# A change to a kernel

A Trainium2 kernel in raw Bass. Each change is traced through the code before it is run; then its result is given, and at the end why.

## The inputs

From the reference program:

~~~python
kernel_name = 'mk_conv_attn_hybrid_d2_conv_nhwc512_r4_12e8d4'
~~~

The reference program's inputs, by name, type and shape:

~~~text
x: float32 [8, 16, 16, 128]
L0_conv_Wf: float32 [128, 16]
L0_conv_bf: float32 [16]
L0_conv_Wg: float32 [128, 16]
L0_conv_bg: float32 [16]
L0_conv_Wh: float32 [128, 16]
L0_conv_bh: float32 [16]
L0_conv_Wv: float32 [16, 128]
L0_conv_bv: float32 [128]
L0_conv_gamma: float32 []
L1_attn_v: float32 [128, 1]
L1_attn_W1: float32 [128, 128]
L1_attn_W2: float32 [128, 128]
L1_attn_W3: float32 [128, 128]
L1_ffn_Wr: float32 [8, 128]
L1_ffn_br: float32 [8]
L1_ffn_W1: float32 [8, 128, 256]
L1_ffn_b1: float32 [8, 256]
L1_ffn_W2: float32 [8, 256, 128]
L1_ffn_b2: float32 [8, 128]
~~~

## The kernel

This version passes the check below.

~~~python
from contextlib import ExitStack
import numpy as np
import concourse.bass as bass
from concourse import mybir
F32 = mybir.dt.float32
BF16 = mybir.dt.bfloat16
F16 = mybir.dt.float16
I32 = mybir.dt.int32
U32 = mybir.dt.uint32
ALU = mybir.AluOpType
ACT = mybir.ActivationFunctionType
AX_X = mybir.AxisListType.X
P = 128
B = 8
S = 256
D = 128
DH = 16
WIN = 5
OLD = WIN - 1
HALF = S // P
TS = 16
TILES = S // TS
E = 8
HID = 256
HH = HID // P
UNITS = E * HH
LEAD = 7
ACC_LAG = 11
W5 = WIN * B
W4 = OLD * B
HCOLS = (S + WIN) * B
STG = (TS + WIN) * B
B2_STEP = 14
EPS = 1e-5
WS = 64.0
NODES = 64
NODE_H = (np.log(22.0) - np.log(1e-8)) / (NODES - 1)
def node_constants():
    a = np.exp(np.log(1e-8) + NODE_H * np.arange(NODES)).astype(np.float32)
    h = np.float32(NODE_H)
    return a, h, float(np.sum(float(h) * np.tanh(a.astype(np.float64))))
def shape_constants():
    a, h, _ = node_constants()
    c = np.zeros((P, 2 * P + 1 + E + W4), np.float32)
    c[:, 0:P] = np.eye(P)
    c[0:NODES, P:2 * P] = h * np.float32(WS)
    c[NODES, P:2 * P] = 1.0
    c[0:NODES, 2 * P] = a / 2
    c[:, 2 * P + 1:2 * P + 1 + E] = np.arange(E)
    for j in range(OLD):
        c[:, 2 * P + 1 + E + j * B:2 * P + 1 + E + (j + 1) * B] = -np.log(OLD - j) * WS
    return c
def build(nc, x, Wf, bf, Wg, bg, Wh, bh, Wv, bv, gamma, v, W1, W2, W3, Wr, br, F1, b1, F2, b2, consts, out):
    K0 = node_constants()[2]
    x_tok_dram = x.rearrange("b h w c -> b (h w) c").rearrange("b (u p) c -> p (b u) c", p=P)
    out_dram = out.rearrange("b h w c -> b (h w) c")
    with ExitStack() as ctx:
        def sb(name, shape, dt=F32):
            return ctx.enter_context(nc.sbuf_tensor(name, shape, dt))
        def pair(name, shape, dt=F32):
            return [sb(f"{name}{i}", shape, dt) for i in range(2)]
        def sem(name):
            return ctx.enter_context(nc.semaphore(name))
        bank = [ctx.enter_context(nc.psum_tensor(f"bank{i}", [P, 512], F32)) for i in range(8)]
        cst = sb("cst", [P, 2 * P + 1 + E + W4])
        ident = cst[:, 0:P]
        fold_w = cst[:, P:2 * P]
        half_nodes = cst[0:NODES, 2 * P:2 * P + 1]
        iota8 = cst[:, 2 * P + 1:2 * P + 1 + E]
        g_init = cst[:, 2 * P + 1 + E:]
        w1 = sb("w1", [P, D])
        w2 = sb("w2", [P, D])
        w3 = sb("w3", [P, D])
        w13 = sb("w13", [P, D])
        vcol = sb("vcol", [P, 1])
        vrep = sb("vrep", [P, P])
        def parts(name, n):
            return [sb(f"{name}_{i}", [P, n], F16) for i in range(2)]
        w2p, w3p, w13p, vp, nvp, wrp = (parts(n, P if n != "wrp" else E) for n in ("w2p", "w3p", "w13p", "vp", "nvp", "wrp"))
        f1p = parts("f1p", E * HID)
        f1s = sb("f1s", [P, E * HID])
        wfg = sb("wfg", [P, 48])
        wh = sb("wh", [P, DH])
        bfg = sb("bfg", [48, 1])
        bhc = sb("bhc", [DH, 1])
        gam = sb("gam", [DH, 1])
        wv = sb("wv", [DH, P])
        bvc = sb("bvc", [P, 1])
        wr_rows = sb("wr_rows", [E, D])
        wrT = sb("wrT", [P, E])
        brb = sb("brb", [P, E])
        f1 = sb("f1", [P, E, HID])
        f2 = sb("f2", [P, UNITS, D])
        b1_rows = sb("b1_rows", [UNITS, P])
        b1T = sb("b1T", [P, UNITS])
        b2s = sb("b2s", [E, D])
        neghalf = sb("neghalf", [P, HALF])
        x_tok = sb("x_tok", [P, B * HALF, D])
        xT = sb("xT", [P, B, S])
        fT = sb("fT", [DH, B, S])
        gT = sb("gT", [DH, B, S])
        hh = sb("hh", [P, B * HALF, DH])
        nmax = pair("nmax", [P, HALF])
        esum = pair("esum", [P, HALF])
        rsum = pair("rsum", [P, HALF])
        prob = pair("prob", [P, HALF, S])
        probT = pair("probT", [P, HALF, S])
        ctxT = pair("ctxT", [DH, S])
        t1T = sb("t1T", [P, S, B])
        bst = pair("bst", [P, HALF, 6])
        bmv = pair("bmv", [P, HALF, 2])
        bve = pair("bve", [P, HALF])
        brs = pair("brs", [P, HALF])
        bnm = pair("bnm", [P, HALF])
        hn = pair("hn", [P, HALF, D])
        hT = sb("hT", [P, S + WIN, B])
        hp = [sb(f"hp{i}", [P, S + WIN, B], F16) for i in range(2)]
        hst = pair("hst", [P, STG])
        hpst = [pair(f"hpst{i}_", [P, STG], F16) for i in range(2)]
        Tf = pair("Tf", [P, W5])
        Tp = [pair(f"Tp{i}_", [P, W5], F16) for i in range(2)]
        th = pair("th", [P, W5, 2])
        GF = pair("GF", [P, W4])
        Z = pair("Z", [NODES, W4])
        DE = pair("DE", [P, W5, 2])
        CC = pair("CC", [P, W5 + B, 2])
        C16 = pair("C16", [P, B, 2], F16)
        R2 = pair("R2", [P, B], F16)
        yh = sb("yh", [P, B])
        ybuf = pair("ybuf", [P, TS, B])
        t2T = sb("t2T", [P, B, TS])
        acc = pair("acc", [P, D])
        mst = sb("mst", [P, 6])
        mmv = sb("mmv", [P, 2])
        mve = sb("mve", [P, 1])
        mrs = sb("mrs", [P, 1])
        xn = sb("xn", [P, D])
        xnT = [pair(f"xnT{i}_", [P, P], F16) for i in range(2)]
        lg = sb("lg", [P, E])
        top = sb("top", [P, 8])
        topi = sb("topi", [P, 8], U32)
        topf = sb("topf", [P, 8])
        mask0 = sb("mask0", [P, E])
        mask = sb("mask", [P, E])
        dl = sb("dl", [P, E])
        ul = sb("ul", [P, E])
        rl = sb("rl", [P, E])
        el = sb("el", [P, E])
        es = sb("es", [P, 1])
        ers = sb("ers", [P, 1])
        rprob = sb("rprob", [P, E])
        r2 = sb("r2", [P, E])
        comb = pair("comb", [P, E])
        combT = sb("combT", [E, P])
        hid = pair("hid", [P, P])
        psA = bank[0:2]
        psS = bank[2:4]
        psH = bank[4]
        psO = bank[5:7]
        psT = bank[7]
        def hidden(k, u):
            return (psA if k >= TILES and u % 2 else [psH] * 2)[0][:, 0:P]
        ld_cst, ld_w, ld_attn, ld_bias, ld_ffn = (sem(n) for n in ("ld_cst", "ld_w", "ld_attn", "ld_bias", "ld_ffn"))
        ld_x = [sem(f"ld_x{g}") for g in range(4)]
        prep = sem("prep")
        pads, init = sem("pads"), sem("init")
        xt_ps, xt_sb, xt_sb_act, fg_ps, f_sb, g_sb, hh_ps, hh_sb = (
            sem(n) for n in ("xt_ps", "xt_sb", "xt_sb_act", "fg_ps", "f_sb", "g_sb", "hh_ps", "hh_sb"))
        wt_ps, wt_sb = sem("wt_ps"), sem("wt_sb")
        sc_ps, mx_done, exp_done, rs_done, pn_done = (sem(n) for n in ("sc_ps", "mx_done", "exp_done", "rs_done", "pn_done"))
        pt_ps, pt_sb, cx_ps, cx_sb, o_ps, t1_done = (sem(n) for n in ("pt_ps", "pt_sb", "cx_ps", "cx_sb", "o_ps", "t1_done"))
        tk_ps, bst_done, bmv_done, bve_done, brs_done, bnm_done = (
            sem(n) for n in ("tk_ps", "bst_done", "bmv_done", "bve_done", "brs_done", "bnm_done"))
        hn_done, ht_ps, ht_done = sem("hn_done"), sem("ht_ps"), sem("ht_done")
        hst_loaded = sem("hst_loaded")
        hpst_loaded = [sem(f"hpst_loaded{i}") for i in range(2)]
        h1_done, h2_done = sem("h1_done"), sem("h2_done")
        split, fsplit = sem("split"), sem("fsplit")
        projected = sem("projected")
        t1_ready = sem("t1_ready")
        tf_ready = sem("tf_ready")
        t2_ready = sem("t2_ready")
        score_ready = sem("score_ready")
        th_ready = sem("th_ready")
        crit_ready = sem("crit_ready")
        z_ready = sem("z_ready")
        r1_ready = sem("r1_ready")
        r2_ready = sem("r2_ready")
        g_ready = sem("g_ready")
        f_ready = sem("f_ready")
        y_ready = sem("y_ready")
        yh_ready = sem("yh_ready")
        c_ready = sem("c_ready")
        d_ready = sem("d_ready")
        e_ready = sem("e_ready")
        t2_done, tok_ps, copied, stats, aggr, ve_done, rstd_done, xn_done, xn_ps, xnT_done, xnT2_done, lg_ps = (
            sem(n) for n in ("t2_done", "tok_ps", "copied", "stats", "aggr", "ve_done", "rstd_done", "xn_done",
                             "xn_ps", "xnT_done", "xnT2_done", "lg_ps"))
        lg_done, top_done, topi_done, topf_done, m0_done, mask_done, dl_done, ul_done, rl_done, r2_done, el_done = (
            sem(n) for n in ("lg_done", "top_done", "topi_done", "topf_done", "m0_done", "mask_done", "dl_done",
                             "ul_done", "rl_done", "r2_done", "el_done"))
        es_done, ers_done, comb_done, ct_ps, ct_done, b2_ps, b2_done = (
            sem(n) for n in ("es_done", "ers_done", "comb_done", "ct_ps", "ct_done", "b2_ps", "b2_done"))
        prob_done = sem("prob_done")
        up_ps, gelu_done = sem("up_ps"), sem("gelu_done")
        down_ps, acc_done = sem("down_ps"), sem("acc_done")
        stored = sem("stored")
        SPLITS = 4 * 2 + 2 + 2
        block = ctx.enter_context(nc.Block())
        def bc(ap, n=WIN):
            return ap.unsqueeze(1).to_broadcast([P, n, B])
        def in5(ap):
            return ap.rearrange("p (w b) -> p w b", b=B)
        def over_tiles(eng, tile):
            for k in range(2):
                tile(k, TS * k, TS, True)
            with eng.Fori(0, (TILES - 2) // 2) as p:
                base = p * (2 * TS)
                tile(2, base + 2 * TS, TS, True)
                tile(3, base + 3 * TS, TS, True)
            tile(TILES, TS * TILES, TS, False)
            tile(TILES + 1, TS * (TILES + 1), ACC_LAG, False)
        def experts_step(k, base, i, last):
            j, jb = k - 1, base - TS
            j2, jb2 = k - 2, base - 2 * TS
            has, has2 = j >= 0 and not last, j2 >= 0
            unit = expert = None
            if i >= LEAD and has:
                unit = (j % 2, jb, i - LEAD)
            if i < LEAD and has2:
                unit = (j2 % 2, jb2, i - LEAD + UNITS)
            if i >= ACC_LAG and (i - ACC_LAG) % 2 == 0 and has:
                expert = (j % 2, jb, (i - ACC_LAG) // 2)
            if i < ACC_LAG and (i - ACC_LAG) % 2 == 0 and has2 and (i + TS - ACC_LAG) // 2 < E:
                expert = (j2 % 2, jb2, (i + TS - ACC_LAG) // 2)
            return ((j % 2, jb) if has else None), unit, expert
        @block.sync
        def _(sp):
            sp.dma_start(cst[:, :], consts).then_inc(ld_cst, 16)
            for g in range(4):
                sp.dma_start(x_tok[:, 4 * g:4 * g + 4, :], x_tok_dram[:, 4 * g:4 * g + 4, :]).then_inc(ld_x[g], 16)
            for dst, src in ((w1[:, :], W1), (w2[:, :], W2), (w3[:, :], W3), (vcol[:, :], v)):
                sp.dma_start(dst, src).then_inc(ld_w, 16)
            sp.dma_start(brb[:, :], br.partition_broadcast(P)).then_inc(ld_ffn, 16)
            sp.dma_start(wr_rows[:, :], Wr).then_inc(ld_ffn, 16)
            sp.dma_start(b1_rows[:, :], b1.rearrange("e (u p) -> (e u) p", p=P)).then_inc(ld_ffn, 16)
            sp.dma_start(b2s[:, :], b2).then_inc(ld_ffn, 16)
            sp.dma_start(f1[:, :, :], F1.rearrange("e d h -> d e h")).then_inc(ld_ffn, 16)
            sp.dma_start(f2[:, :, :], F2.rearrange("e (u p) d -> p (e u) d", p=P)).then_inc(ld_ffn, 16)
            staged = [(hT, hst, hst_loaded)] + [(hp[i], hpst[i], hpst_loaded[i]) for i in range(2)]
            def load(m, base):
                for src, dst, done in staged:
                    flat = src[:, :, :].rearrange("p t b -> p (t b)")
                    sp.dma_start(dst[m % 2][:, :], flat[:, bass.ds(base * B, STG)]).then_inc(done, 16)
            def reload(m, base):
                sp.wait_ge(th_ready, base - TS + 1)
                load(m, base)
            def store(j, base):
                end = base + TS
                sp.wait_ge(acc_done, end)
                sp.wait_ge(b2_done, end)
                sp.dma_start(out_dram[:, bass.ds(base, TS), :], acc[j % 2][:, :]).then_inc(stored, 16)
            sp.wait_ge(ht_done, B)
            sp.wait_ge(pads, 3)
            sp.wait_ge(h2_done, B)
            load(2, 2 * TS)
            for _, _, done in staged:
                sp.wait_ge(done, 16)
            load(3, 3 * TS)
            with sp.Fori(0, (TILES - 4) // 2) as p:
                base = p * (2 * TS)
                for j in range(2):
                    store(j, base + j * TS)
                    reload(j, base + (j + 4) * TS)
            for j in range(TILES - 4, TILES):
                store(j, j * TS)
            sp.wait_ge(stored, (TILES + 1) * TS)
        @block.gpsimd
        def _(pool):
            for t in [hT] + hp:
                pool.memset(t[:, S:S + WIN, :], 0.0).then_inc(pads, 1)
            pool.memset(neghalf[:, :], -0.5).then_inc(pads, 1)
            pool.dma_start(bhc[:, :], bh.rearrange("(p o) -> p o", o=1)).then_inc(ld_bias, 16)
            pool.dma_start(bvc[:, :], bv.rearrange("(p o) -> p o", o=1)).then_inc(ld_bias, 16)
            pool.dma_start(gam[:, :], gamma.partition_broadcast(DH)).then_inc(ld_bias, 16)
            pool.memset(acc[1][:, :], 0.0).then_inc(stored, TS)
            pool.wait_ge(pads, 4)
            for b in range(B):
                pool.wait_ge(bve_done, b + 1)
                pool.tensor_tensor(brs[b % 2][:, :], bve[b % 2][:, :], neghalf[:, :], ALU.pow).then_inc(brs_done, 1)
            pool.tensor_scalar(f1s[:, :], f1[:, :, :].rearrange("p e h -> p (e h)"), WS, None, ALU.mult).then_inc(fsplit, 1)
            pool.wait_ge(fsplit, 1)
            pool.tensor_copy(f1p[0][:, :], f1s[:, :]).then_inc(fsplit, 1)
            pool.wait_ge(fsplit, 2)
            pool.tensor_tensor(f1p[1][:, :], f1s[:, :], f1p[0][:, :], ALU.subtract).then_inc(fsplit, 1)
            def tile(k, base, steps, chain):
                early, _, _ = experts_step(k, base, 0, k > TILES)
                if early:
                    par, jb = early
                    pool.wait_ge(y_ready, jb + TS)
                    t1 = t1T[:, :, :].rearrange("p t b -> p (t b)")[:, bass.ds(jb * B, TS * B)]
                    pool.tensor_tensor(t2T[:, :, :].rearrange("p b t -> p t b"), in5(t1), ybuf[par][:, :, :], ALU.add
                                       ).then_inc(t2_done, TS)
                    pool.wait_ge(ve_done, jb + TS)
                    pool.tensor_tensor(mrs[:, :], mve[:, :], neghalf[:, 0:1], ALU.pow).then_inc(rstd_done, TS)
                    pool.wait_ge(rstd_done, jb + TS)
                    pool.wait_ge(copied, jb + TS)
                    pool.tensor_scalar(xn[:, :], acc[par][:, :], mmv[:, 0:1], mrs[:, 0:1], ALU.subtract, ALU.mult
                                       ).then_inc(xn_done, TS)
                    pool.wait_ge(ers_done, jb + TS)
                    pool.tensor_scalar(rprob[:, :], el[:, :], ers[:, 0:1], None, ALU.mult).then_inc(prob_done, TS)
                    pool.wait_ge(mask_done, jb + TS)
                    pool.wait_ge(prob_done, jb + TS)
                    pool.tensor_tensor(comb[par][:, :], rprob[:, :], mask[:, :], ALU.mult).then_inc(comb_done, TS)
            over_tiles(pool, tile)
        @block.scalar
        def _(act):
            act.dma_start(wfg[:, 0:DH], Wf).then_inc(ld_attn, 16)
            act.dma_start(wfg[:, 32:32 + DH], Wg).then_inc(ld_attn, 16)
            act.dma_start(bfg[0:DH, :], bf.rearrange("(p o) -> p o", o=1)).then_inc(ld_attn, 16)
            act.dma_start(bfg[32:32 + DH, :], bg.rearrange("(p o) -> p o", o=1)).then_inc(ld_attn, 16)
            act.dma_start(wh[:, :], Wh).then_inc(ld_attn, 16)
            act.dma_start(wv[:, :], Wv).then_inc(ld_attn, 16)
            for g in (1, 3):
                act.wait_ge(xt_ps, g + 1)
                act.copy(xT[:, 2 * g:2 * g + 2, :].rearrange("p b s -> p (b s)"), bank[g][:, :]).then_inc(xt_sb_act, 1)
            def copy_g(c):
                act.wait_ge(ld_attn, 16 * 6)
                act.wait_ge(fg_ps, c + 1)
                act.activation(gT[:, 2 * c:2 * c + 2, :].rearrange("p b s -> p (b s)"), bank[6 + c % 2][32:32 + DH, :],
                               ACT.Identity, bias=bfg[32:32 + DH, 0:1]).then_inc(g_sb, 1)
            def copy_hh():
                act.wait_ge(hh_ps, 1)
                act.copy(hh[:, :, :].rearrange("p i d -> p (i d)"), bank[4][:, 0:B * HALF * DH]).then_inc(hh_sb, 1)
            def exp_rows(b):
                act.wait_ge(mx_done, b + 1)
                if b >= 2:
                    act.wait_ge(pt_ps, b - 1)
                for u in range(HALF):
                    act.activation(prob[b % 2][:, u, :], bank[b % 2][:, u * S:(u + 1) * S], ACT.Exp,
                                   bias=nmax[b % 2][:, u:u + 1], accum_out=esum[b % 2][:, u:u + 1]).then_inc(exp_done, 1)
            def copy_probT(b):
                act.wait_ge(pt_ps, b + 1)
                if b >= 2:
                    act.wait_ge(cx_ps, b - 1)
                act.copy(probT[b % 2][:, :, :].rearrange("p j n -> p (j n)"), bank[2 + b % 2][:, :]).then_inc(pt_sb, 1)
            def normalise(b):
                act.wait_ge(bnm_done, b + 1)
                act.wait_ge(brs_done, b + 1)
                if b >= 2:
                    act.wait_ge(ht_ps, b - 1)
                for u in range(HALF):
                    act.activation(hn[b % 2][:, u, :], bank[6][:, u * P:(u + 1) * P], ACT.Identity,
                                   bias=bnm[b % 2][:, u:u + 1], scale=brs[b % 2][:, u:u + 1]).then_inc(hn_done, 1)
            def copy_hT(b):
                act.wait_ge(ht_ps, b + 1)
                act.copy(hp[0][:, 0:S, b], bank[7][:, 0:S]).then_inc(h1_done, 1)
                act.copy(hT[:, 0:S, b], bank[7][:, 0:S]).then_inc(ht_done, 1)
            copy_g(0)
            for i in range(B + 4):
                if i < 3:
                    copy_g(i + 1)
                if i < B:
                    exp_rows(i)
                if i == B:
                    act.wait_ge(prep, 2)
                    act.activation(ul[:, :], vrep[:, 0:E], ACT.Gelu)
                if i == 1:
                    copy_hh()
                if 0 <= i - 1 < B:
                    copy_probT(i - 1)
                if 0 <= i - 4 < B:
                    copy_hT(i - 4)
                if 0 <= i - 3 < B:
                    normalise(i - 3)
            def tanh_of_item(p):
                act.activation(Tp[0][p][:, :], psA[p][:, 0:W5], ACT.Tanh, scale=1 / WS).then_inc(t1_ready, 1)
                act.activation(Tf[p][:, :], psA[p][:, 0:W5], ACT.Tanh, scale=1 / WS).then_inc(tf_ready, 1)
            act.wait_ge(projected, 1)
            tanh_of_item(1)
            act.wait_ge(z_ready, 1)
            act.activation(GF[1][0:NODES, :], Z[1][:, :], ACT.Tanh, bias=half_nodes, scale=half_nodes).then_inc(f_ready, 1)
            def tile(k, base, steps, chain):
                for i in range(steps):
                    first = k == 0 and i == 0
                    n = base + i
                    p = (i - 1) % 2
                    early, unit, _ = experts_step(k, base, i, k > TILES)
                    if chain and not first:
                        act.wait_ge(projected, n + 1)
                        tanh_of_item(p)
                    if early:
                        par, jb = early
                        if i == 4:
                            act.wait_ge(xn_ps, jb + TS)
                            act.copy(xnT[0][par][:, :], psT[:, 0:P]).then_inc(xnT_done, TS)
                        if i == 8:
                            act.wait_ge(dl_done, jb + TS)
                            act.activation(ul[:, :], dl[:, :], ACT.Tanh, scale=0.5).then_inc(ul_done, TS)
                    if chain and not first:
                        act.wait_ge(score_ready, n)
                        act.activation(th[p][:, 0:W4, 1], psS[p][:, 0:W4], ACT.Tanh, bias=-K0 / 2, scale=0.5 / WS
                                       ).then_inc(th_ready, 1)
                    if early and i == 1:
                        act.wait_ge(stats, jb + TS)
                        if k >= 2:
                            act.wait_ge(stored, jb)
                        act.copy(acc[par][:, :], psT[:, 0:P]).then_inc(copied, TS)
                    if early and i == 8:
                        act.wait_ge(ul_done, jb + TS)
                        act.activation(rl[:, :], ul[:, :], ACT.Identity, bias=1.0, scale=-1.0).then_inc(rl_done, TS)
                    if chain and not first:
                        act.wait_ge(z_ready, n + 1)
                        act.activation(GF[p][0:NODES, :], Z[p][:, :], ACT.Tanh, bias=half_nodes, scale=half_nodes).then_inc(f_ready, 1)
                    if unit:
                        jp, jb, u = unit
                        act.wait_ge(up_ps, jb + u + 1)
                        act.activation(hid[u % 2][:, :], hidden(k, u), ACT.Gelu, bias=b1T[:, u:u + 1], scale=1 / WS
                                       ).then_inc(gelu_done, 1)
            over_tiles(act, tile)
        @block.tensor
        def _(pe):
            pe.wait_ge(ld_cst, 16)
            for g in range(4):
                pe.wait_ge(ld_x[g], 16)
                for c in range(4):
                    mm = pe.transpose(bank[g][:, c * P:(c + 1) * P], x_tok[:, 4 * g + c, :], ident)
                mm.then_inc(xt_ps, 1)
            def project_fg(c):
                pe.wait_ge((xt_sb, xt_sb_act)[c % 2], c // 2 + 1)
                if c == 0:
                    pe.wait_ge(ld_attn, 16 * 6)
                    pe.wait_ge(prep, 1)
                if c >= 2:
                    pe.wait_ge(f_sb, c - 1)
                    pe.wait_ge(g_sb, c - 1)
                pe.matmul(bank[6 + c % 2][0:48, :], wfg[:, :], xT[:, 2 * c:2 * c + 2, :].rearrange("p b s -> p (b s)"),
                          start=True, stop=True).then_inc(fg_ps, 1)
            def project_h():
                pe.wait_ge(xt_sb, 2)
                pe.wait_ge(xt_sb_act, 2)
                for t in range(B * HALF):
                    mm = pe.matmul(bank[4][:, t * DH:(t + 1) * DH],
                                   xT[:, t // HALF, (t % HALF) * P:(t % HALF + 1) * P], wh[:, :], start=True, stop=True)
                mm.then_inc(hh_ps, 1)
                pe.wait_ge(ld_ffn, 16 * 6)
                pe.transpose(bank[5][:, 0:E], wr_rows[:, :], ident[0:E, 0:E])
                pe.transpose(bank[5][:, 64:64 + UNITS], b1_rows[:, :], ident[0:UNITS, 0:UNITS]).then_inc(wt_ps, 1)
            def scores(b):
                pe.wait_ge(f_sb, b // 2 + 1)
                pe.wait_ge(g_sb, b // 2 + 1)
                if b < 2:
                    pe.wait_ge((xt_sb, xt_sb_act)[b], 1)
                if b >= 2:
                    pe.wait_ge(exp_done, 2 * (b - 1))
                for u in range(HALF):
                    mm = pe.matmul(bank[b % 2][:, u * S:(u + 1) * S], fT[:, b, u * P:(u + 1) * P], gT[:, b, :],
                                   start=True, stop=True)
                mm.then_inc(sc_ps, 1)
            def transpose_prob(b):
                pe.wait_ge(pn_done, b + 1)
                if b >= 2:
                    pe.wait_ge(pt_sb, b - 1)
                for j in range(HALF):
                    for u in range(HALF):
                        mm = pe.transpose(bank[2 + b % 2][:, j * S + u * P:j * S + (u + 1) * P],
                                          prob[b % 2][:, u, j * P:(j + 1) * P], ident)
                mm.then_inc(pt_ps, 1)
            def context(b):
                pe.wait_ge(pt_sb, b + 1)
                pe.wait_ge(hh_sb, 1)
                if b >= 1:
                    pe.wait_ge(cx_sb, b)
                for j in range(HALF):
                    mm = pe.matmul(bank[4][0:DH, 0:S], hh[:, HALF * b + j, :], probT[b % 2][:, j, :],
                                   start=(j == 0), stop=(j == HALF - 1))
                mm.then_inc(cx_ps, 1)
            def project_out(b):
                pe.wait_ge(cx_sb, b + 1)
                pe.wait_ge(wt_sb, 1)
                if b >= 1:
                    pe.wait_ge(t1_done, b)
                pe.matmul(bank[5][:, 0:S], wv[:, :], ctxT[b % 2][:, :], start=True, stop=True).then_inc(o_ps, 1)
            def transpose_t1(b):
                pe.wait_ge(t1_done, b + 1)
                if b >= 1:
                    pe.wait_ge(hn_done, 2 * b)
                    pe.wait_ge(bst_done, 2 * b)
                for u in range(HALF):
                    mm = pe.transpose(bank[6][:, u * P:(u + 1) * P], t1T[:, u * P:(u + 1) * P, b], ident)
                mm.then_inc(tk_ps, 1)
            def transpose_h(b):
                pe.wait_ge(hn_done, 2 * (b + 1))
                if b >= 1:
                    pe.wait_ge(ht_done, b)
                    pe.wait_ge(h2_done, b)
                for u in range(HALF):
                    mm = pe.transpose(bank[7][:, u * P:(u + 1) * P], hn[b % 2][:, u, :], ident)
                mm.then_inc(ht_ps, 1)
            project_fg(0)
            for i in range(B + 4):
                if i < 3:
                    project_fg(i + 1)
                if i < B:
                    scores(i)
                if 0 <= i - 3 < B:
                    transpose_t1(i - 3)
                if 0 <= i - 2 < B:
                    context(i - 2)
                if 0 <= i - 4 < B:
                    transpose_h(i - 4)
                if i == 0:
                    project_h()
                if 0 <= i - 1 < B:
                    transpose_prob(i - 1)
                if 0 <= i - 2 < B:
                    project_out(i - 2)
            pe.wait_ge(pads, 3)
            pe.wait_ge(h1_done, B)
            pe.wait_ge(h2_done, B)
            pe.wait_ge(exp_done, 2 * B)
            pe.wait_ge(split, SPLITS)
            PRODUCTS = [(0, 0), (1, 0), (0, 1)]
            ALL_PRODUCTS = PRODUCTS + [(1, 1)]
            def product(out, weight, data, start, stop, which=PRODUCTS):
                for n, (i, j) in enumerate(which):
                    mm = pe.matmul(out, weight[i], data[j], start=(start and n == 0),
                                   stop=(stop and n == len(which) - 1))
                return mm
            w2w, w3w, w13w, vw, nvw = ([t[:, :] for t in w] for w in (w2p, w3p, w13p, vp, nvp))
            def h_parts(k, i, steps):
                if k < 2:
                    return [hp[j][:, k * TS + i:k * TS + i + steps, :].rearrange("p t b -> p (t b)") for j in range(2)]
                return [hpst[j][k % 2][:, i * B:(i + steps) * B] for j in range(2)]
            product(psA[1][:, 0:W5], w2w, h_parts(0, 0, WIN), True, True).then_inc(projected, 1)
            def early_work(i, par, jb):
                if i == 0:
                    pe.wait_ge(t2_done, jb + TS)
                    pe.transpose(psT[:, 0:P], t2T[:, :, :].rearrange("p b t -> p (b t)"), ident).then_inc(tok_ps, TS)
                if i == 3:
                    pe.wait_ge(xn_done, jb + TS)
                    pe.transpose(psT[:, 0:P], xn[:, :], ident).then_inc(xn_ps, TS)
                if i == 5:
                    pe.wait_ge(xnT_done, jb + TS)
                    pe.wait_ge(xnT2_done, jb + TS)
                    for n, (i3, j2) in enumerate(PRODUCTS):
                        mm = pe.matmul(psT[:, 0:E], xnT[j2][par][:, :], wrp[i3][:, :], start=(n == 0),
                                       stop=(n == len(PRODUCTS) - 1))
                    mm.then_inc(lg_ps, TS)
                if i == 11:
                    pe.wait_ge(comb_done, jb + TS)
                    pe.transpose(psT[0:E, 0:P], comb[par][:, :], ident).then_inc(ct_ps, TS)
                if i == 13:
                    pe.wait_ge(ct_done, jb + TS)
                    pe.matmul(psT[:, 0:P], combT[:, :], b2s[:, :], start=True, stop=True).then_inc(b2_ps, TS)
            def tile(k, base, steps, chain):
                for i in range(steps):
                    first = k == 0 and i == 0
                    n = base + i
                    p = (i - 1) % 2
                    early, unit, _ = experts_step(k, base, i, k > TILES)
                    q = i % 2
                    if chain and not first:
                        relu = [bc(C16[p][:, :, 1]), bc(R2[p][:, :])]
                        pe.wait_ge(r1_ready, n)
                        product(in5(psA[p][:, 0:W5]), w3w, relu, False, False, ALL_PRODUCTS[:2])
                        pe.wait_ge(r2_ready, n)
                        product(in5(psA[p][:, 0:W5]), w3w, relu, False, True, ALL_PRODUCTS[2:]).then_inc(projected, 1)
                        pe.wait_ge(g_ready, n)
                        product(psS[p][:, 0:W4], nvw, [Tp[j][1 - p][:, B:W5] for j in range(2)], True, False)
                        pe.wait_ge(f_ready, n)
                        pe.matmul(psS[p][:, 0:W4], fold_w, GF[1 - p][:, :], start=False, stop=False)
                        tanh4 = [Tp[j][p][:, 0:W4] for j in range(2)]
                        pe.wait_ge(t1_ready, n + 1)
                        product(psS[p][:, 0:W4], vw, tanh4, False, False, PRODUCTS[:2])
                    if chain:
                        if i == 0 and k > 1:
                            for done in hpst_loaded:
                                pe.wait_ge(done, base - TS)
                        if first:
                            pe.wait_ge(tf_ready, 1)
                        product(psA[q][:, 0:W5], w2w, h_parts(k, i + 1, WIN), True, False)
                        product(in5(psA[q][:, 0:W5]), w13w, [bc(h) for h in h_parts(k, i, 1)],
                                False, False)
                        pe.wait_ge(t2_ready, n + 1)
                    if chain and not first:
                        product(psS[p][:, 0:W4], vw, tanh4, False, True, PRODUCTS[2:]).then_inc(score_ready, 1)
                    _, before, _ = (experts_step(k, base, i - 1, k > TILES) if i else
                                    experts_step(k - 1, base - TS, TS - 1, k - 1 > TILES))
                    if before and not (k >= TILES and unit):
                        pe.wait_ge(gelu_done, before[1] + before[2] + 1)
                    elif before:
                        pe.wait_ge(gelu_done, before[1] + before[2] + (1 if k == TILES and i == 0 else 0))
                    if unit:
                        jp, jb, u = unit
                        if not before:
                            if k == 1 and u == 0:
                                pe.wait_ge(fsplit, 3)
                            else:
                                pe.wait_ge(gelu_done, jb + u)
                        product(hidden(k, u), [f1p[m][:, u * P:(u + 1) * P] for m in range(2)],
                                [xnT[m][jp][:, :] for m in range(2)], True, True).then_inc(up_ps, 1)
                    if before:
                        jp, jb, u = before
                        e, half = u // HH, u % HH
                        pe.wait_ge(gelu_done, jb + u + 1)
                        if half == 0 and not (k == 1 and e < 2):
                            pe.wait_ge(acc_done, jb + 2 * (e - 2) + 2)
                        mm = pe.matmul(psO[e % 2][:, 0:D], hid[u % 2][:, :], f2[:, u, :],
                                       start=(half == 0), stop=(half == HH - 1))
                        if half == HH - 1:
                            mm.then_inc(down_ps, 2)
                    if early:
                        early_work(i, *early)
            over_tiles(pe, tile)
        @block.vector
        def _(dve):
            def split2(whole, to, done):
                dve.tensor_scalar(to[0][:, :], whole, WS, None, ALU.mult).then_inc(split, 1)
                dve.wait_ge(split, done + 1)
                dve.scalar_tensor_tensor(to[1][:, :], whole, WS, to[0][:, :], ALU.mult, ALU.subtract).then_inc(split, 1)
                return done + 2
            dve.memset(wfg[:, DH:32], 0.0).then_inc(prep, 1)
            for g in (0, 2):
                dve.wait_ge(xt_ps, g + 1)
                dve.tensor_copy(xT[:, 2 * g:2 * g + 2, :].rearrange("p b s -> p (b s)"), bank[g][:, :]).then_inc(xt_sb, 1)
            dve.wait_ge(ld_w, 16 * 4)
            dve.tensor_copy(vrep[:, :], vcol[:, 0:1].to_broadcast([P, P])).then_inc(prep, 1)
            dve.tensor_tensor(w13[:, :], w1[:, :], w3[:, :], ALU.add).then_inc(prep, 1)
            def copy_f(c):
                dve.wait_ge(ld_attn, 16 * 6)
                dve.wait_ge(fg_ps, c + 1)
                dve.tensor_scalar(fT[:, 2 * c:2 * c + 2, :].rearrange("p b s -> p (b s)"), bank[6 + c % 2][0:DH, :],
                                  bfg[0:DH, 0:1], None, ALU.add).then_inc(f_sb, 1)
            copy_f(0)
            def split_weights():
                dve.wait_ge(prep, 3)
                done = 0
                for whole, to in ((w2, w2p), (w3, w3p), (w13, w13p), (vrep, vp)):
                    done = split2(whole[:, :], to, done)
                dve.wait_ge(split, done)
                for i in range(2):
                    dve.tensor_scalar(nvp[i][:, :], vp[i][:, :], -1.0, None, ALU.mult).then_inc(split, 1)
                return done + 2
            def row_max(b):
                dve.wait_ge(sc_ps, b + 1)
                if b >= 2:
                    dve.wait_ge(exp_done, 2 * (b - 1))
                dve.tensor_reduce(nmax[b % 2][:, :], bank[b % 2][:, :].rearrange("p (u m) -> p u m", u=HALF),
                                  AX_X, ALU.max, negate=True).then_inc(mx_done, 1)
            def normalise_prob(b):
                dve.wait_ge(exp_done, 2 * (b + 1))
                dve.reciprocal(rsum[b % 2][:, :], esum[b % 2][:, :]).then_inc(rs_done, 1)
                dve.wait_ge(rs_done, b + 1)
                for u in range(HALF):
                    ins = dve.tensor_scalar(prob[b % 2][:, u, :], prob[b % 2][:, u, :], rsum[b % 2][:, u:u + 1], None,
                                            ALU.mult)
                ins.then_inc(pn_done, 1)
            def context(b):
                dve.wait_ge(ld_bias, 16 * 3)
                dve.wait_ge(cx_ps, b + 1)
                if b >= 2:
                    dve.wait_ge(o_ps, b - 1)
                dve.tensor_scalar(ctxT[b % 2][:, :], bank[4][0:DH, 0:S], bhc[:, 0:1], gam[:, 0:1], ALU.add, ALU.mult
                                  ).then_inc(cx_sb, 1)
            def residual(b):
                dve.wait_ge(o_ps, b + 1)
                dve.scalar_tensor_tensor(t1T[:, :, b], bank[5][:, 0:S], bvc[:, 0:1], xT[:, b, :], ALU.add, ALU.add
                                         ).then_inc(t1_done, 1)
            def moments(b):
                dve.wait_ge(tk_ps, b + 1)
                for u in range(HALF):
                    dve.bn_stats(bst[b % 2][:, u, :], bank[6][:, u * P:(u + 1) * P]).then_inc(bst_done, 1)
                dve.wait_ge(bst_done, 2 * (b + 1))
                if b >= 2:
                    dve.wait_ge(bnm_done, b - 1)
                for u in range(HALF):
                    ins = dve.bn_aggr(bmv[b % 2][:, u, :], bst[b % 2][:, u, :])
                ins.then_inc(bmv_done, 1)
                dve.wait_ge(bmv_done, b + 1)
                if b >= 2:
                    dve.wait_ge(brs_done, b - 1)
                dve.tensor_scalar(bve[b % 2][:, :], bmv[b % 2][:, :, 1], EPS, None, ALU.add).then_inc(bve_done, 1)
            def shift(b):
                dve.wait_ge(brs_done, b + 1)
                if b >= 2:
                    dve.wait_ge(hn_done, 2 * (b - 1))
                dve.scalar_tensor_tensor(bnm[b % 2][:, :], bmv[b % 2][:, :, 0], -1.0, brs[b % 2][:, :], ALU.mult,
                                         ALU.mult).then_inc(bnm_done, 1)
            def second_part_h(b):
                dve.wait_ge(ht_ps, b + 1)
                dve.wait_ge(h1_done, b + 1)
                dve.wait_ge(ht_done, b + 1)
                dve.tensor_tensor(hp[1][:, 0:S, b], bank[7][:, 0:S], hp[0][:, 0:S, b], ALU.subtract).then_inc(h2_done, 1)
            def initial_state():
                for q in range(2):
                    dve.memset(th[q][:, :, 0], 0.0).then_inc(init, 1)
                    dve.memset(th[q][:, W4:W5, 1], 1.0).then_inc(init, 1)
                    dve.memset(CC[q][:, :, :], 0.0).then_inc(init, 1)
                    dve.memset(GF[q][NODES:P, :], 0.0).then_inc(init, 1)
                    dve.memset(Z[q][:, :], 1.0).then_inc(z_ready if q == 1 else init, 1)
                dve.memset(C16[0][:, :, :], 0.0).then_inc(r1_ready, 1)
                dve.memset(R2[0][:, :], 0.0).then_inc(r2_ready, 1)
            for i in range(B + 4):
                if i < 3:
                    copy_f(i + 1)
                if i < B:
                    row_max(i)
                if 0 <= i - 3 < B:
                    moments(i - 3)
                if 0 <= i - 2 < B:
                    context(i - 2)
                if i < B:
                    normalise_prob(i)
                if 0 <= i - 3 < B:
                    shift(i - 3)
                if 0 <= i - 2 < B:
                    residual(i - 2)
                if 0 <= i - 4 < B:
                    second_part_h(i - 4)
                if i == 0:
                    done = split_weights()
                if i == 1:
                    dve.wait_ge(wt_ps, 1)
                    dve.tensor_copy(wrT[:, :], bank[5][:, 0:E]).then_inc(prep, 1)
                    dve.tensor_copy(b1T[:, :], bank[5][:, 64:64 + UNITS]).then_inc(wt_sb, 1)
                    dve.wait_ge(prep, 4)
                    split2(wrT[:, :], wrp, done)
                if i == B + 1:
                    initial_state()
            dve.wait_ge(init, 9)
            dve.tensor_copy(GF[1][NODES:P, :], g_init[NODES:P, :]).then_inc(g_ready, 1)
            dve.wait_ge(tf_ready, 1)
            dve.wait_ge(t1_ready, 1)
            dve.tensor_tensor(Tp[1][1][:, :], Tf[1][:, :], Tp[0][1][:, :], ALU.subtract).then_inc(t2_ready, 1)
            dve.wait_ge(ht_done, B)
            dve.tensor_copy(ybuf[0][:, 0, :], hT[:, 0, :]).then_inc(y_ready, 1)
            for side, ready in ((0, d_ready), (1, e_ready)):
                dve.tensor_scalar(DE[0][:, :, side].rearrange("p (w b) -> p w b", b=B), bc(hT[:, 0, :]), 0.5, None,
                                  ALU.mult).then_inc(ready, 1)
            def early_work(i, par, jb, other):
                n = jb + TS
                if i == 1:
                    dve.wait_ge(tok_ps, n)
                    dve.bn_stats(mst[:, :], psT[:, 0:P]).then_inc(stats, TS)
                if i == 2:
                    dve.wait_ge(stats, n)
                    dve.bn_aggr(mmv[:, :], mst[:, :]).then_inc(aggr, TS)
                    dve.wait_ge(aggr, n)
                    dve.tensor_scalar(mve[:, :], mmv[:, 1:2], EPS, None, ALU.add).then_inc(ve_done, TS)
                if i == 5:
                    dve.wait_ge(xnT_done, n)
                    dve.tensor_tensor(xnT[1][par][:, :], psT[:, 0:P], xnT[0][par][:, :], ALU.subtract
                                      ).then_inc(xnT2_done, TS)
                if i == 6:
                    dve.wait_ge(lg_ps, n)
                    dve.scalar_tensor_tensor(lg[:, :], psT[:, 0:E], 1 / WS, brb[:, :], ALU.mult, ALU.add
                                             ).then_inc(lg_done, TS)
                    dve.wait_ge(lg_done, n)
                    dve.max(top[:, :], lg[:, :]).then_inc(top_done, TS)
                if i == 7:
                    dve.wait_ge(top_done, n)
                    dve.max_index(topi[:, :], top[:, :], lg[:, :]).then_inc(topi_done, TS)
                    dve.tensor_scalar(dl[:, :], lg[:, :], top[:, 0:1], None, ALU.subtract).then_inc(dl_done, TS)
                if i == 8:
                    dve.wait_ge(topi_done, n)
                    dve.tensor_copy(topf[:, :], topi[:, :]).then_inc(topf_done, TS)
                    dve.wait_ge(topf_done, n)
                    dve.tensor_scalar(mask0[:, :], iota8, topf[:, 0:1], None, ALU.is_equal).then_inc(m0_done, TS)
                if i == 9:
                    dve.wait_ge(rl_done, n)
                    dve.reciprocal(r2[:, :], rl[:, :]).then_inc(r2_done, TS)
                    other()
                    dve.wait_ge(r2_done, n)
                    dve.scalar_tensor_tensor(el[:, :], ul[:, :], 1.0, r2[:, :], ALU.add, ALU.mult).then_inc(el_done, TS)
                    dve.wait_ge(m0_done, n)
                    dve.scalar_tensor_tensor(mask[:, :], iota8, topf[:, 1:2], mask0[:, :], ALU.is_equal, ALU.add
                                             ).then_inc(mask_done, TS)
                if i == 10:
                    dve.wait_ge(el_done, n)
                    dve.reduce_sum(es[:, :], el[:, :], AX_X).then_inc(es_done, TS)
                    dve.wait_ge(es_done, n)
                    dve.reciprocal(ers[:, :], es[:, :]).then_inc(ers_done, TS)
                if i == 12:
                    dve.wait_ge(ct_ps, n)
                    dve.tensor_copy(combT[:, :], psT[0:E, 0:P]).then_inc(ct_done, TS)
                if i == B2_STEP:
                    dve.wait_ge(b2_ps, n)
                    dve.wait_ge(acc_done, jb + 2 * ((i - ACC_LAG + 1) // 2))
                    dve.tensor_tensor(acc[par][:, :], acc[par][:, :], psT[:, 0:P], ALU.add).then_inc(b2_done, TS)
            def mix(p, a, b, out=None):
                flat = [t[:, a:b, :].rearrange("p c two -> p (c two)") for t in (out or CC[p], th[p], DE[p])]
                return dve.tensor_tensor_scan(flat[0], flat[1], flat[2], 0.0, ALU.mult, ALU.add)
            def halves(to, frm, side, by):
                return dve.scalar_tensor_tensor(DE[to][:, :, side].rearrange("p (w b) -> p w b", b=B),
                                                CC[frm][:, B:W5 + B, 1].rearrange("p (w b) -> p w b", b=B), by,
                                                bc(yh[:, :]), ALU.mult, ALU.add)
            def add_expert(par, jb, e):
                dve.wait_ge(down_ps, jb + 2 * (e + 1))
                if e == 0:
                    dve.wait_ge(comb_done, jb + TS)
                    dve.wait_ge(copied, jb + TS)
                else:
                    dve.wait_ge(acc_done, jb + 2 * e)
                if e == (B2_STEP + 1 - ACC_LAG) // 2:
                    dve.wait_ge(b2_done, jb + TS)
                dve.scalar_tensor_tensor(acc[par][:, :], psO[e % 2][:, 0:D], comb[par][:, e:e + 1], acc[par][:, :],
                                         ALU.mult, ALU.add).then_inc(acc_done, 2)
            def tile(k, base, steps, chain):
                for i in range(steps):
                    n = base + i
                    p, q = (i - 1) % 2, i % 2
                    early, _, expert = experts_step(k, base, i, k > TILES)
                    if chain and not (k == 0 and i == 0):
                        dve.wait_ge(tf_ready, n + 1)
                        dve.tensor_tensor(Tp[1][p][:, :], Tf[p][:, :], Tp[0][p][:, :], ALU.subtract
                                          ).then_inc(t2_ready, 1)
                        if not (k == 0 and i == 1):
                            halves(p, q, 1, 0.5).then_inc(e_ready, 1)
                    def other():
                        if expert:
                            add_expert(*expert)
                    if early:
                        early_work(i, *early, other)
                    if not (early and i == 9):
                        other()
                    if chain and not (k == 0 and i == 0):
                        dve.wait_ge(th_ready, n)
                        dve.wait_ge(d_ready, n)
                        dve.wait_ge(e_ready, n)
                        mix(p, 0, B, C16[q]).then_inc(r1_ready, 1)
                        mix(p, 0, B).then_inc(crit_ready, 1)
                        dve.scalar_tensor_tensor(Z[p][:, 0:W4 - B], th[p][0:NODES, B:W4, 1], -1.0,
                                                 th[p][0:NODES, B:W4, 1], ALU.mult, ALU.max).then_inc(z_ready, 1)
                        attended = CC[p][:, 0:B, 1]
                        dve.wait_ge(crit_ready, n)
                        dve.wait_ge(r1_ready, n + 1)
                        dve.scalar_tensor_tensor(R2[q][:, :], attended, 0.0, C16[q][:, :, 1], ALU.max, ALU.subtract
                                                 ).then_inc(r2_ready, 1)
                        if i == 0 and k > 1:
                            dve.wait_ge(hst_loaded, base - TS)
                        h = hT[:, k * TS + i, :] if k < 2 else hst[k % 2][:, i * B:(i + 1) * B]
                        y = ybuf[k % 2][:, i, :]
                        dve.scalar_tensor_tensor(y, attended, 0.0, h, ALU.max, ALU.add
                                                 ).then_inc(y_ready, 1)
                        dve.tensor_scalar(GF[p][NODES:P, 0:W4 - B], psS[p][NODES:P, B:W4], -K0 * WS, 0.0, ALU.add, ALU.min
                                          ).then_inc(g_ready, 1)
                        mix(p, B, W5).then_inc(c_ready, 1)
                        dve.wait_ge(y_ready, n + 1)
                        dve.tensor_scalar(yh[:, :], y, 0.5, None, ALU.mult).then_inc(yh_ready, 1)
                        dve.wait_ge(c_ready, n)
                        dve.wait_ge(yh_ready, n)
                        halves(q, p, 0, -0.5).then_inc(d_ready, 1)
            over_tiles(dve, tile)
_INS = ["x", "L0_conv_Wf", "L0_conv_bf", "L0_conv_Wg", "L0_conv_bg", "L0_conv_Wh", "L0_conv_bh", "L0_conv_Wv",
        "L0_conv_bv", "L0_conv_gamma", "L1_attn_v", "L1_attn_W1", "L1_attn_W2", "L1_attn_W3", "L1_ffn_Wr",
        "L1_ffn_br", "L1_ffn_W1", "L1_ffn_b1", "L1_ffn_W2", "L1_ffn_b2"]
def kernel(**inputs):
    import numpy as _np
    import concourse.bacc as _bacc
    from concourse import mybir as _mybir
    from concourse.bass_utils import run_bass_kernel_spmd as _run
    nc = _bacc.Bacc("TRN2", target_bir_lowering=False, num_devices=1)
    arrays, args = {}, []
    for name in _INS:
        a = _np.ascontiguousarray(inputs[name])
        arrays[f"in_{name}_dram"] = a
        args.append(nc.dram_tensor(f"in_{name}_dram", a.shape, _mybir.dt.from_np(a.dtype), kind="ExternalInput").ap())
    c = shape_constants()
    arrays["shape_constants_dram"] = c
    args.append(nc.dram_tensor("shape_constants_dram", c.shape, F32, kind="ExternalInput").ap())
    args.append(nc.dram_tensor("out_0_dram", (8, 16, 16, 128), F32, kind="ExternalOutput").ap())
    build(nc, *args)
    r = _run(nc, [arrays], core_ids=[0])
    return r.results[0]["out_0_dram"]
~~~

## The check

Each version is built for the chip and then run in the instruction-level simulator with its race detector on. The run must end, and the outputs must be finite and agree with the reference within bounds. A version can fail by a data race, a semaphore race, a deadlock, NaN or inf, wrong values, a read of memory that it has not written, or a refusal by the build. The simulator fills memory that was never written with NaN and refuses most reads of bytes that still belong to an earlier tile.

## Change 1, to the kernel above

~~~diff
--- before.py
+++ after.py
@@ -409,14 +409,14 @@
                     if early and i == 8:
                         act.wait_ge(ul_done, jb + TS)
                         act.activation(rl[:, :], ul[:, :], ACT.Identity, bias=1.0, scale=-1.0).then_inc(rl_done, TS)
-                    if chain and not first:
-                        act.wait_ge(z_ready, n + 1)
-                        act.activation(GF[p][0:NODES, :], Z[p][:, :], ACT.Tanh, bias=half_nodes, scale=half_nodes).then_inc(f_ready, 1)
                     if unit:
                         jp, jb, u = unit
                         act.wait_ge(up_ps, jb + u + 1)
                         act.activation(hid[u % 2][:, :], hidden(k, u), ACT.Gelu, bias=b1T[:, u:u + 1], scale=1 / WS
                                        ).then_inc(gelu_done, 1)
+                    if chain and not first:
+                        act.wait_ge(z_ready, n + 1)
+                        act.activation(GF[p][0:NODES, :], Z[p][:, :], ACT.Tanh, bias=half_nodes, scale=half_nodes).then_inc(f_ready, 1)
             over_tiles(act, tile)
         @block.tensor
         def _(pe):
@@ -566,13 +566,7 @@
                         product(in5(psA[p][:, 0:W5]), w3w, relu, False, False, ALL_PRODUCTS[:2])
                         pe.wait_ge(r2_ready, n)
                         product(in5(psA[p][:, 0:W5]), w3w, relu, False, True, ALL_PRODUCTS[2:]).then_inc(projected, 1)
-                        pe.wait_ge(g_ready, n)
                         product(psS[p][:, 0:W4], nvw, [Tp[j][1 - p][:, B:W5] for j in range(2)], True, False)
-                        pe.wait_ge(f_ready, n)
-                        pe.matmul(psS[p][:, 0:W4], fold_w, GF[1 - p][:, :], start=False, stop=False)
-                        tanh4 = [Tp[j][p][:, 0:W4] for j in range(2)]
-                        pe.wait_ge(t1_ready, n + 1)
-                        product(psS[p][:, 0:W4], vw, tanh4, False, False, PRODUCTS[:2])
                     if chain:
                         if i == 0 and k > 1:
                             for done in hpst_loaded:
@@ -582,8 +576,14 @@
                         product(psA[q][:, 0:W5], w2w, h_parts(k, i + 1, WIN), True, False)
                         product(in5(psA[q][:, 0:W5]), w13w, [bc(h) for h in h_parts(k, i, 1)],
                                 False, False)
+                    if chain and not first:
+                        pe.wait_ge(g_ready, n)
+                        pe.wait_ge(f_ready, n)
+                        pe.matmul(psS[p][:, 0:W4], fold_w, GF[1 - p][:, :], start=False, stop=False)
+                        tanh4 = [Tp[j][p][:, 0:W4] for j in range(2)]
+                        pe.wait_ge(t1_ready, n + 1)
+                        product(psS[p][:, 0:W4], vw, tanh4, False, False, PRODUCTS[:2])
                         pe.wait_ge(t2_ready, n + 1)
-                    if chain and not first:
                         product(psS[p][:, 0:W4], vw, tanh4, False, True, PRODUCTS[2:]).then_inc(score_ready, 1)
                     _, before, _ = (experts_step(k, base, i - 1, k > TILES) if i else
                                     experts_step(k - 1, base - TS, TS - 1, k - 1 > TILES))
@@ -599,7 +599,7 @@
                             else:
                                 pe.wait_ge(gelu_done, jb + u)
                         product(hidden(k, u), [f1p[m][:, u * P:(u + 1) * P] for m in range(2)],
-                                [xnT[m][jp][:, :] for m in range(2)], True, True).then_inc(up_ps, 1)
+                                [xnT[m][jp][:, :] for m in range(2)], True, True, ALL_PRODUCTS).then_inc(up_ps, 1)
                     if before:
                         jp, jb, u = before
                         e, half = u // HH, u % HH
~~~

### Trace

1. Hunks, in order.
- ACT, `tile`: the GF tanh (`z_ready`, `GF[p]`, `Z[p]`, `f_ready`) moves behind the Gelu (`up_ps`, `hid`, `gelu_done`).
- PE, first part: `wait_ge(g_ready, n)` leaves the place before the `nvw` product into `psS[p]`. The fold matmul, `tanh4` and the first `vw` products leave too.
- PE, second part: these return after the two `psA[q]` products, inside `if chain and not first`. `wait_ge(t2_ready, n + 1)`, formerly under plain `if chain`, is now under that guard.
- PE, hidden product: `ALL_PRODUCTS`, four matmuls instead of three, into `hidden(k, u)`.

2. ACT order: can Gelu before GF close a cycle? At step n Gelu waits `up_ps` for the unit PE issues at step n. PE reaches that after `f_ready >= n`, which ACT supplied at step n-1 (the prologue gives 1), and `t2_ready >= n+1`, which follows step n's `tf_ready`. PE also waits `gelu_done >= jb + u`, an earlier Gelu. At k=1, i=7, u=0 it waits `fsplit >= 3`, which Pool reaches before its tiles. `f_ready = n+1` is first needed at PE step n+1. No cycle; the chain is only later.

3. `psS[p]` without the g wait: can `start=True` overwrite a bank still being read? At n=5, p=0. The last readers of `psS[0]` belong to step 3: the ACT tanh giving `th_ready` 3 and the DVE op writing GF, which gives `g_ready` 4. PE at step 4 already waited `g_ready >= 4`. `r1_ready >= 5` comes from DVE step 4, after its `th_ready >= 4`. Both readers are finished. DVE's step 4 GF op reads `psS[1]`, another bank. For n=1 the bank is `psS[0]`, whose earlier user is the attention phase; `pt_sb` waits in `context` cover the ACT copies. This closes.

4. GF operand: the fold matmul reads `GF[1 - p]`, written by ACT (lower rows) and DVE (upper rows). Both `g_ready >= n` and `f_ready >= n` stand directly before it.

5. `psA[q]` products now precede the t1 and g/f waits. At n=5, q=1: ACT reads `psA[1]` in step 4, ending with `tf_ready` 5. PE step 4 waited `t2_ready >= 5`, and DVE raises that only after `tf_ready >= 5`. At n=1, q=1: ACT's prologue reads of `psA[1]` end at `tf_ready` 1, which PE waits for at `first`. Ordered.
The staged `hpst` reads still follow `hpst_loaded`, and precede the `score_ready` that leads to `th_ready` for the reload.

6. Which wait now protects `Tp[1][1-p]` in the `nvw` product? At n=5, 1-p = 1, written by DVE at step 4 with `t2_ready` 5, and step 4 of PE waited for 5. For n >= 2 this holds, including across Fori trips and at n=255.

7. For n=1, p=0 and 1-p=1. `product(psS[p]..., nvw, [Tp[j][1 - p][:, B:W5] ...])` reads `Tp[0][1]` and `Tp[1][1]`. The latter is written by the DVE prologue: `dve.tensor_tensor(Tp[1][1]..., Tf[1], Tp[0][1], ALU.subtract).then_inc(t2_ready, 1)`. Formerly PE step 0 waited `t2_ready >= 1`. Now `first` skips it.

8. Does another wait on PE imply that write? Before the read at n=1, PE waits:
- `tf_ready >= 1`: ACT only, and DVE begins its subtract on the same event.
- `r1_ready >= 1` and `r2_ready >= 1`: met by the memsets in `initial_state()`, before the subtract.
- `g_ready >= 1` is met by the GF copy, also before the subtract, and now stands after the read anyway.
- `t2_ready >= 2` comes after the read.
Step 0 has no unit or early work. Nothing orders DVE's write of `Tp[1][1]` with PE's read. `Tp[0][1]` itself is covered by `tf_ready`.

9. Would the read come too early in time? About ten small matmuls stand between, so the DVE result has probably landed and the values may be right. The order rests on timing alone. The Trainium skill's overview page says engines run in parallel and meet only through semaphores.

10. Hidden product: the fourth term uses `f1p[1]` and `xnT[1]`, both already read by the three-term list, under `fsplit` and `xnT2_done`. `stop` follows `len(which) - 1`. It adds a small low-order correction, and `up_ps` fires on the last matmul.

11. Weighing: the other moves are covered by earlier waits. The missing `t2_ready >= 1` leaves one unordered write/read pair on `Tp[1][1]` on every schedule, at n=1. The forecast is a data race, found ahead of any wrong value; an unwritten read would need DVE to be unusually late.

Verdict before the run: it fails with a data race (chance of passing: 4 in 100).

### Result

The version failed with a data race.

~~~text
RaceCondition: Single-core race (core 0)
WRITE(Tp1_1) without proper synchronization with prior op READ(Tp1_1) which is PE instruction #158, but this WRITE is only synchronized with PE instructions through #145.
Prior Instruction I-1449 :  PE Matmult out=[dt.float32@bank2_set:[[512, 128], [1, 32]]] in=[dt.float16@Tp1_1_set+8:[[40, 128], [1, 32]], dt.float16@nvp_0_set:[[128, 128], [1, 128]]] start_tensor_calc=False stop_tensor_calc=False tile_size=(128, 128) tile_position=(0, 0) 
Current Instruction I-3849 : DVE TensorTensor wait:S[t1_ready]>=1 out=[dt.float16@Tp1_1_set:[[40, 128], [1, 40]]] in=[dt.float32@Tf1_set:[[40, 128], [1, 40]], dt.float16@Tp0_1_set:[[40, 128], [1, 40]]] op=AluOpType.subtract  update:S[t2_ready]++1
~~~

## Trying a fix

Steps 7 and 8 found this: the READ of Tp1_1 (PE #158, into bank2) is the n=1 nvw product, and the WRITE is DVE's prologue subtract, synchronized with PE only through #145. PE needs that subtract's t2_ready increment before step 1.

~~~diff
--- before.py
+++ after.py
@@ -574,4 +574,5 @@
                         if first:
                             pe.wait_ge(tf_ready, 1)
+                            pe.wait_ge(t2_ready, 1)
                         product(psA[q][:, 0:W5], w2w, h_parts(k, i + 1, WIN), True, False)
                         product(in5(psA[q][:, 0:W5]), w13w, [bc(h) for h in h_parts(k, i, 1)],
~~~

The wait in PE step 0 puts DVE's prologue subtract before the n=1 read; later steps already wait for t2_ready n+1. It cannot deadlock: the subtract needs only init, tf_ready and t1_ready, and ACT supplies the latter two after the first projected, which PE raises before step 0. The moved psS, psA and GF accesses remain covered by earlier waits. A second hidden race is the remaining risk, and looks small. Chance of passing: 93 in 100.

The patched version passed the check.

The run confirms the cure: PE now passes `t2_ready` 1 at step 0, and no hidden fault shows, though the patched version was not run on a chip. The reorders and the fourth hidden product stay. The wait stands earlier than it must: step 0's two `psA[0]` products, which do not read `Tp1_1`, now wait for the subtract too. A wait behind those products, where it stood before the change, would also do. So would one in step 1 ahead of the `nvw` product, so the increment is needed before that read and not before all of step 1.

## Why change 1 failed

Before the change `pe.wait_ge(t2_ready, n + 1)` stood under plain `if chain`, so step 0 waited for 1. Under `if chain and not first`, the first remaining wait, for 2, follows the read. The deciding rule comes from the Trainium skill's overview page: engines run in parallel and are ordered only by semaphores. A chip could therefore read `Tp1_1` before the subtract has written it; not run.

The trace in hindsight. The forecast was right, and steps 7 and 8 decided it.

Step 9 goes wrong in "the DVE result has probably landed". That was a guess about timing, and the message lists PE's read as the prior instruction and the DVE write as the current one. Step 11 repeats it in "would need DVE to be unusually late". The ten matmuls of step 9 recount correctly up to the `nvw` group; twelve stand between the `tf_ready` wait and the reported read.

The patched version keeps the ACT reorder, the late `g_ready` wait, the early `psA[q]` products from step 1 on and the fourth hidden product. The check accepts them together, in line with steps 2 to 6 and 10; no run tested one alone.

To carry over. When a semaphore wait moves under a guard that skips the first trip, find which accesses its first value covered, and check that another wait orders them before the first access that relied on it.
